# A change to a kernel

A Trainium2 kernel in raw Bass. Each change is traced through the code before it is run; then its result is given, and at the end why.

## The kernel

This version passes the check below. Parts that the changes do not touch are left out, as marked.

~~~python
from contextlib import ExitStack
import numpy as np
import concourse.bass as bass
from concourse import mybir
F32 = mybir.dt.float32
F32R = mybir.dt.float32r
I32 = mybir.dt.int32
ALU = mybir.AluOpType
ACT = mybir.ActivationFunctionType
AX = mybir.AxisListType
P = 128
N_NODES = 6250
# ... lines 13 to 15 left out
N_TILES = 50
N_PAD = N_TILES * P
LAST_TILE = N_NODES // P
PAIR = 2
UNITS = N_TILES // PAIR
UNROLL = 5
ROUNDS = UNITS // UNROLL
GAT_LAYERS, GAT_HEADS, GAT_DIM = 3, 4, 64
MIX_DIM = 32
GAT_ROW = D + GAT_HEADS
GAT_SUM = GAT_ROW + GAT_HEADS
LN_EPS = 1e-5
BIG = 2.0 ** 100
# ... lines 29 to 35 stand in the diff
SLOTS = 24
STEP_ROUNDS = STEPS_RUN // SLOTS
assert STEP_ROUNDS * SLOTS == STEPS_RUN
BLOCKS = -(-STEPS_RUN // P)
STEPS_PAD = BLOCKS * P
EDGE_WORDS = ["src", "dst", "prev", "next", "kind", "weight"]
class Count:
    def __init__(self, engine, sem):
        self.engine, self.sem, self.base, self.n = engine, sem, 0, 0
# ... lines 45 to 49 left out
        self.before, self.per = self.base + self.n, per
        self.base, self.n = self.before + i * per, 0
    def leave(self, trips):
        assert self.n == self.per, (self.n, self.per)
# ... lines 54 to 56 left out
class Space:
# ... lines 58 to 63 left out
    def sb(self, name, shape, dt=F32):
        return self.stack.enter_context(self.nc.sbuf_tensor(f"{self.tag}_{name}", shape, dt))
    def ps(self, name, shape, dt=F32):
        return self.stack.enter_context(self.nc.psum_tensor(f"{self.tag}_{name}", shape, dt))
    def sem(self, name):
        assert self.next <= LAST_SEM
        self.next += 1
        return self.stack.enter_context(self.nc.semaphore(f"{self.tag}_{name}", num=self.next - 1))
# ... lines 72 to 84 left out
def build_tables(nc, io, dram, keep, gathers):
    with ExitStack() as stack:
        sp_ = Space(nc, stack, "tab")
        sb, ps, sem = sp_.sb, sp_.ps, sp_.sem
        ident, iota_row = keep["ident"], keep["iota_row"]
        pad_int = sb("pad_int", [1, 4, P], I32)
        zeros = sb("zeros", [P, D])
# ... lines 92 to 128 left out
        before = sb("before", [P, N_TILES])
        has = sb("has", [P, N_TILES])
        position = sb("position", [P, N_TILES])
        bank = [ps(f"bank{i}", [P, 512]) for i in range(8)]
        s_pads, s_fill, s_consts, s_iota = sem("pads"), sem("fill"), sem("consts"), sem("iota")
# ... lines 134 to 153 left out
        with nc.Block() as block:
            @block.gpsimd
            def _(pool):
# ... lines 157 to 169 left out
                nc.gpsimd.iota(iota_int[:, :], [[1, P]], base=0, channel_multiplier=0).then_inc(s_iota, 1)
                pool.wait_ge(s_iota, 1)
# ... lines 172 to 186 left out
            def _(sp):
# ... lines 188 to 214 left out
                sp.dma_start(dram["x0"][N_NODES:N_NODES + rest // 2, :], zeros[0:rest // 2, :]).then_inc(s_fill, 16)
                sp.dma_start(dram["x0"][N_NODES + rest // 2:, :], zeros[0:rest - rest // 2, :]).then_inc(s_fill, 16)
# ... lines 217 to 232 left out
            def _(dve):
# ... lines 234 to 240 left out
                dve.wait_ge(s_iota, 1)
# ... lines 242 to 253 left out
                half = CHUNKS // 2
# ... lines 255 to 361 left out
            def _(pe):
                pe.wait_ge(s_path, 1)
                pe.wait_ge(s_consts, 1)
                half = CHUNKS // 2
# ... lines 366 to 383 left out
                nc.tensor.matmul(bank[7][:, 0:WINDOWS], ones[:, :], cross_row[:, 0:STEPS_RUN:WINDOW], start=True, stop=True).then_inc(s_psum, 1)
# ... lines 385 to 485 left out
        before, rounds_back = [q for q in range(s) if q % size == s % size], 0
# ... lines 487 to 494 left out
        bank, left, behind = self.place(name, u)
# ... lines 496 to 570 left out
class Projection:
    PE_BODY = [("turn", 0), ("project", 0)]
    def __init__(self, nc, space, io, dram, keep, gathers, layer, scores, banks):
        sb, sem = space.sb, space.sem
# ... lines 575 to 608 left out
    def turn_act(self, act, p):
        act.wait_ge(self.s_ht, p + 1)
        self.nc.scalar.copy(self.ht[:, p % UNROLL].rearrange("p a n -> p (a n)"), self.ring.bank("turn", p)[:, :]).then_inc(self.s_htc, 1)
    def project_pe(self, pe, p):
        u = p % UNROLL
        bank = self.ring.enter(pe, "project", p)
# ... lines 615 to 624 left out
    def project_act(self, act, p):
# ... lines 626 to 629 left out
        self.nc.scalar.copy(self.row[:, u, :, 0:D], self.ring.bank("project", p)[:, :].rearrange("p (i d) -> p i d", i=PAIR)).then_inc(self.s_row, 1)
# ... lines 631 to 670 left out
def gnn_input(nc, io, dram, keep, gathers, scores):
# ... lines 672 to 675 left out
    with ExitStack() as stack:
        space = Space(nc, stack, "gin")
        sb, sem = space.sb, space.sem
# ... lines 679 to 692 left out
        with nc.Block() as block:
# ... lines 694 to 764 left out
            def _(act):
                def part(name, g):
# ... lines 767 to 770 left out
                    for p in pairs_of(g):
                        if name == "turn0":
                            act.wait_ge(s_xt, p + 1)
                            nc.scalar.copy(xt[:, p % UNROLL].rearrange("p a n -> p (a n)"), ring.bank(name, p)[:, :]).then_inc(s_xtc, 1)
# ... lines 775 to 813 left out
        before = 0
# ... lines 815 to 844 left out
class Messages:
    GROUP = 8
    SETS = 3
    BANKS = 2
    def __init__(self, nc, space, keep, gathers, table, acc, first_group, n_groups):
        sb, sem = space.sb, space.sem
        assert n_groups % self.SETS == 0
        self.nc, self.keep, self.table, self.acc, self.first_step, self.n_groups = nc, keep, table, acc, first_group * self.GROUP, n_groups
        n = self.GROUP * self.SETS
        self.got = sb("got", [P, n, D])
        self.onehot = sb("onehot", [P, n, P])
        self.bank = [space.ps(f"m_bank{i}", [P, 512]) for i in range(self.BANKS)]
# ... lines 857 to 860 left out
        self.s_hot, self.s_sum, self.s_acc = (sem(f"m_{n}") for n in ("hot", "sum", "acc"))
# ... lines 862 to 870 left out
    def pool(self, pool):
        nc, G, S = self.nc, self.GROUP, self.SETS
        for k in range(self.n_groups):
            if k >= S and k * G < self.n_steps:
                pool.wait_ge(self.s_sum, (k + 1) * (G // 2))
# ... lines 876 to 884 left out
        self.nc.vector.tensor_scalar(self.onehot[:, self.slot(at, j), :], self.keep["iota_row"][:, :], self.keep["dst_tab"][:, k],
                                     self.keep["wt_tab"][:, k], ALU.is_equal, ALU.mult).then_inc(self.s_hot, 1)
    def start_dve(self, dve):
        dve.sem_inc(self.s_acc, 2 * self.BANKS)
        for j in range(self.GROUP):
            self.prepare((0, 0, 0), j)
    def pair_dve(self, dve, at, p):
# ... lines 892 to 898 left out
        dve.wait_ge(self.s_sum, self.number(at, G // 2, p + 1 + self.SETS * G // 2))
        for i in range(2):
            j = 2 * p + i
            dve.wait_ge(self.s_acc, self.number(at, G, j + 2 * self.BANKS))
            rows = self.acc[:, bass.ds(self.tiles[j], 1), :].rearrange("p t d -> p (t d)")
            nc.vector.tensor_tensor(rows, rows, self.bank[p % self.BANKS][:, i * D:(i + 1) * D], ALU.add).then_inc(self.s_acc, 1)
            self.prepare(next_group(at), j)
    def settle(self, dve, at, p):
        done = self.number(at, self.GROUP, 2 * p + 2)
        dve.wait_ge(self.s_acc, (self.n_steps if self.beyond(at, 2 * p) else done) + 2 * self.BANKS)
    def wait_all(self, engine):
        engine.wait_ge(self.s_acc, 2 * self.BANKS + self.n_steps)
    def start_pe(self, pe):
        pe.sem_inc(self.s_sum, self.SETS * self.GROUP // 2)
    def pair_pe(self, pe, at, p):
# ... lines 914 to 916 left out
        pe.wait_ge(self.s_acc, self.number(at, G, 2 * p + 2))
# ... lines 918 to 925 left out
        last.then_inc(self.s_sum, 1)
class MixSums:
# ... lines 928 to 931 left out
        sb, sem = space.sb, space.sem
        self.nc, self.keep, self.kv_sum, self.ones = nc, keep, kv_sum, ones
# ... lines 934 to 943 left out
        self.bank = [space.ps(f"side{i}", [P, 512]) for i in range(3)]
# ... lines 945 to 961 left out
        after = self.pair_no(it, c) + 1
# ... lines 963 to 971 left out
    def dve(self, dve, t, it, tags):
# ... lines 973 to 982 left out
        if name == "stats":
            dve.wait_ge(self.s_x, it[0] * 32 + (self.pair_no(it, t // WINDOW) + 1) * 16)
# ... lines 985 to 1012 left out
    def act(self, act, t, it, tags):
        nc, keep = self.nc, self.keep
# ... lines 1015 to 1019 left out
        elif name == "turn":
            act.wait_ge(self.s_xt, n)
            nc.scalar.copy(self.xt[:, :, :].rearrange("p a n -> p (a n)"), self.bank[0][:, :]).then_inc(self.s_xtc, 1)
# ... lines 1023 to 1069 left out
class MixPairs:
# ... lines 1071 to 1081 left out
        sb, sem = space.sb, space.sem
# ... lines 1083 to 1085 left out
        self.nc, self.keep, self.kv_sum, self.first_pair, self.n_pairs = nc, keep, kv_sum, first_pair, n_pairs
# ... lines 1087 to 1103 left out
        self.bank = [space.ps(f"side{i}", [P, 512]) for i in range(3)]
# ... lines 1105 to 1168 left out
    def dve(self, dve, t, it, tags):
        nc, s0, s1, s2 = self.nc, *self.bank
        for name in self.names(self.DVE_AT, t, tags):
# ... lines 1172 to 1202 left out
            elif name == "att":
                dve.wait_ge(self.s_num, n)
                dve.wait_ge(self.s_z, n)
                nc.vector.tensor_tensor(self.y[:, :, :].rearrange("p i (h d) -> p (i h) d", d=MIX_DIM),
                                        s1[:, :].rearrange("p (h d) -> p h d", d=MIX_DIM),
                                        self.z[:, :].unsqueeze(2).to_broadcast([P, PAIR * 8, MIX_DIM]), ALU.mult).then_inc(self.s_att, 1)
# ... lines 1209 to 1267 left out
    def act(self, act, t, it, tags):
        nc, s0, s1, s2 = self.nc, *self.bank
        for name in self.names(self.ACT_AT, t, tags):
# ... lines 1271 to 1275 left out
            elif name == "turn":
                act.wait_ge(self.s_xt, n)
                nc.scalar.copy(self.xt[:, :, :].rearrange("p a n -> p (a n)"), s0[:, :]).then_inc(self.s_xtc, 1)
# ... lines 1279 to 1281 left out
            elif name == "att_turn":
                act.wait_ge(self.s_att_t, n)
                nc.scalar.copy(self.xt[:, :, :].rearrange("p a n -> p (a n)"), s0[:, :]).then_inc(self.s_att_c, 1)
            elif name == "y1_turn":
                act.wait_ge(self.s_y1t, n)
                nc.scalar.copy(self.neg[:, :, :].rearrange("p a n -> p (a n)"), s0[:, :]).then_inc(self.s_y1c, 1)
# ... lines 1288 to 1366 left out
                if c == self.NF - 1:
                    last = nc.tensor.matmul(out, self.ones[:, :], self.one_row["b2"][:, :], start=False, stop=True)
                    if i == PAIR - 1:
                        last.then_inc(self.s_o2, 1)
def gat_messages(nc, io, dram, keep, gathers, layer, acc, side_of):
    W, H, B = WINDOW, GAT_HEADS, WINDOW_BUFS
# ... lines 1373 to 1385 stand in the diff
    DVE_AT = dict(zip((8, 11, 14, 17, 20, 23, 27), "ABCDEFG"))
    PE_AT = dict(zip((7, 10, 13, 16, 19, 24), "ABCDEF"))
    ACT_AT = dict(zip((20, 22), "EF"))
    with ExitStack() as stack:
# ... lines 1390 to 1402 stand in the diff
        rescale = sb("rescale", [P, H])
        ones = sb("ones", [1, P])
        bank = [space.ps(f"bank{i}", [P, 512]) for i in range(BANKS)]
        control = space.ps("control", [P, 512])
        C, CC = P, P + WH
        ROW, COL = control[0:1, C:C + WH], control[0:WH, CC:CC + 1]
        spread_w = control[:, CC + 1:CC + 1 + 2 * WH + H]
        side = side_of(space, ones)
        stage, rest = side.stage[:, :, :], side.rest[:, :, :, :].rearrange("p j i d -> p (j i d)")
        starts = [(stage[:, 6 + k, :] if k < 2 else rest[:, 0:2 * P]).rearrange("p (j e) -> p j e", j=2) for k in range(3)]
# ... lines 1413 to 1419 stand in the diff
        for place, n in enumerate(gathered):
            gathers.count([place], n)
        s_blocks = space.sems("s_block", 3)
        s_spread_dve, s_d_last, s_d_row, s_d_chain, s_d_col, s_d_spread, s_d_turn, s_d_edge = (
            sem(n) for n in ("s_spread_dve", "s_d_last", "s_d_row", "s_d_chain", "s_d_col", "s_d_spread",
                             "s_d_turn", "s_d_edge"))
# ... lines 1426 to 1429 left out
        names = ("s_hot", "s_scaled", "s_sum", "s_acc", "s_zero", "s_dve", "s_e", "s_et", "s_fwd", "s_fwd_row",
                 "s_chain", "s_carry", "s_back", "s_back_row", "s_back_chain", "s_back_carry", "s_fall", "s_factor", "s_diff", "s_exp",
                 "s_last", "s_turn", "s_weights", "s_rescale", "s_rescaled", "s_used", "s_turns")
        (s_hot, s_scaled, s_sum, s_acc, s_zero, s_dve, s_e, s_et, s_fwd, s_fwd_row, s_chain, s_carry, s_back, s_back_row,
# ... lines 1434 to 1437 left out
        AHEAD = B * W
# ... lines 1439 to 1442 left out
        def beyond(w, i):
            return isinstance(w[0], int) and number(w) * W + i >= STEPS
        ON_DVE = [n for n in range(LAST_STEPS, STEPS) if n % 3 == 2 and n % W >= SCALE_AHEAD]
        def on_dve(w, i):
            return isinstance(w[0], int) and number(w) * W + i in ON_DVE
        phases = side.phases(ITERATIONS)
        def program(engine, softmax_part, sum_step, at, side_part, loop=True):
            def iteration(it, tags, last):
                for c in range(B):
                    v, w = (it[0], it[1] * B + c), (it[0], it[1] * B + c + 1)
                    for i in range(W):
# ... lines 1454 to 1467 left out
        with nc.Block() as block:
            @block.gpsimd
            def _(pool):
                for k in range(WINDOWS * GROUPS):
                    place = k % (B * GROUPS)
                    for j in range(GROUP):
# ... lines 1474 to 1476 left out
                        if n == W:
                            pool.wait_ge(s_d_edge, BLOCKS)
                        if n >= AHEAD and n % RELEASE == 0:
                            pool.wait_ge(s_sum, n + RELEASE)
                        nc.gpsimd.indirect_dma_start(
                            out=got[:, place // GROUPS, place % GROUPS * GROUP + j, 0:GAT_ROW], out_offset=None,
                            in_=dram["feat"][layer % 2],
                            in_offset=bass.IndirectOffsetOnAxis(ap=keep["src_tab"][:, k * GROUP + j:k * GROUP + j + 1], axis=0)
                        ).then_inc(s_got[place][0], 16)
            @block.sync
            def _(sp):
# ... lines 1488 to 1495 left out
                def flags_in(w):
                    b = w[1] % B
                    sp.wait_ge(s_used, w[0] * B + (w[1] + 1))
                    sp.dma_start(flags[:, b].rearrange("k f e -> k (f e)"), flag_rows[bass.ds(w[0] * (B * WH) + w[1] * WH, WH), :]).then_inc(s_flags[b], 16)
                    sp.dma_start(resets[:, b, :, :].rearrange("o f k -> o f k"),
                                 dram["resets"][:, bass.ds(w[0] * (B * W) + w[1] * W, W)].unsqueeze(0)).then_inc(s_flags[b], 16)
# ... lines 1502 to 1514 left out
                        with sp.Fori(0, count) as r:
                            iteration((r, start), tags)
            @block.vector
            def _(dve):
                dve.sem_inc(s_acc, BANKS)
                dve.sem_inc(s_used, B)
# ... lines 1521 to 1527 stand in the diff
                    for h in range(H):
                        last = nc.vector.tensor_tensor_scan(d_step[k % 3][:, :, h], starts[k % 3][:, 0, :], d_step[k % 3][:, :, h], -BIG, ALU.add, ALU.max)
                    last.then_inc(s_d_last, 1)
                scan(0)
                for k in range(BLOCKS):
                    dve.wait_ge(s_d_row, k + 1)
# ... lines 1534 to 1545 left out
                dve.wait_ge(s_d_edge, BLOCKS)
                dve.wait_ge(s_zero, 2)
# ... lines 1548 to 1551 left out
                def softmax_part(name, w):
                    n, b = number(w) + 1, w[1] % B
                    if name == "A":
                        c.base, c.n = number(w) * PER, 0
                        for place in range(b * GROUPS, (b + 1) * GROUPS):
                            sem_got, had = s_got[place]
                            dve.wait_ge(sem_got, min(loaded(w, 16 * GROUP), 16 * gathered[place]) + had)
                        c.done(nc.vector.tensor_tensor(e[:, :, :], got[:, b, :, D:GAT_ROW], d_edge[:, bass.ds(number(w) * W, W), :], ALU.add))
                        nc.vector.scalar_tensor_tensor(e[:, :, :], e[:, :, :], 0.2, e[:, :, :], ALU.mult, ALU.max).then_inc(s_e, 1)
                    elif name == "B":
                        dve.wait_ge(s_et, n)
                        dve.wait_ge(s_flags[b], loaded(w, 32))
                        c.done(nc.vector.tensor_tensor(seg[:, :], control[0:WH, 0:P], flags[:, b, 4, :], ALU.add))
                        nc.vector.tensor_tensor_scan(seg[:, :], flags[:, b, 0, :], seg[:, :], -BIG, ALU.add, ALU.max).then_inc(s_fwd, 1)
# ... lines 1566 to 1571 left out
                    elif name == "D":
# ... lines 1573 to 1575 left out
                        nc.vector.tensor_tensor_scan(top[:, ::-1], flags[:, b, 1, ::-1], seg[:, ::-1], -BIG, ALU.add, ALU.max).then_inc(s_back, 1)
                    elif name == "E":
                        dve.wait_ge(s_back_row, n)
                        for h in range(H):
                            last = nc.vector.tensor_tensor_scan(chain[:, 1, W - 1::-1, h], resets[:, b, 1, ::-1], control[0:1, C + WH - H + h::-H][:, 0:W],
# ... lines 1581 to 1585 left out
                        c.done(nc.vector.tensor_copy(chain[:, 0, 0, :], chain[:, 0, W, :]))
                    elif name == "F":
                        dve.wait_ge(s_back_carry, n)
                        c.done(nc.vector.tensor_copy(carry[:, 1:2], COL))
                        c.done(nc.vector.scalar_tensor_tensor(top[:, :], flags[:, b, 3, :], carry[:, 1:2], top[:, :], ALU.add, ALU.max))
                        c.done(nc.vector.tensor_tensor(weight[:, :], control[0:WH, 0:P], top[:, :], ALU.subtract))
                        nc.vector.tensor_scalar(weight[:, :], weight[:, :], 0.0, None, ALU.min).then_inc(s_diff, 1)
                        nc.vector.scalar_tensor_tensor(last_top[:, :], flags[:, b, 1, :], -1.0 / BIG, top[:, :], ALU.mult, ALU.mult).then_inc(s_last, 1)
                        dve.wait_ge(s_last, n)
                        dve.sem_inc(s_used, 1)
                    else:
                        assert c.n == PER
                        dve.wait_ge(s_turn, n)
                        nc.vector.tensor_copy(got[:, b, :, D:].rearrange("p k (j h) -> p j k h", j=2),
                                              spread_w[:, 0:2 * WH].rearrange("p (j k h) -> p j k h", j=2, h=H)).then_inc(s_weights, 1)
                        nc.vector.tensor_scalar(rescale[:, :], spread_w[:, 2 * WH:2 * WH + H], -1.0, keep["cross"][:, bass.ds(number(w), 1)],
                                                ALU.add, ALU.mult).then_inc(s_rescale, 1)
                def sum_step(v, i):
                    n = number(v) * W + i
                    def rows(m, cols):
                        return acc[:, bass.ds(tiles[m], 1), cols].rearrange("p t d -> p (t d)")
                    def tiles_of(m):
                        _, loaded_tiles = nc.values_load_multi_w_load_instructions(
                            keep["tile_row"][0:1, m:m + TILES_AT_ONCE], engines=[mybir.EngineType.DVE], min_val=0, max_val=LAST_TILE,
                            skip_runtime_bounds_check_because="build_tables keeps tiles at most LAST_TILE")
                        tiles.update(zip(range(m, m + TILES_AT_ONCE), loaded_tiles))
                    def add(j):
# ... lines 1613 to 1620 stand in the diff
                        del tiles[m]
                    def hot(g):
# ... lines 1623 to 1633 stand in the diff
                        dve.wait_ge(s_acc, n + BANKS)
                        f = rows(n, slice(0, D)).rearrange("p (h d) -> p h d", h=H)
                        nc.vector.scalar_tensor_tensor(f, rescale[:, :].unsqueeze(2).to_broadcast([P, H, GAT_DIM]), 1.0, f, ALU.add, ALU.mult)
                        s = rows(n, slice(D, GAT_ROW))
                        nc.vector.scalar_tensor_tensor(s, rescale[:, :], 1.0, s, ALU.add, ALU.mult).then_inc(s_rescaled, 1)
                    if i % TILES_AT_ONCE == TILES_AT_ONCE // 2 and n + TILES_AT_ONCE // 2 < STEPS:
                        tiles_of(n + TILES_AT_ONCE // 2)
                    if i % GROUP == GROUP // 2 and number(v) * W + (i // GROUP + 1) * GROUP < STEPS:
                        hot(i // GROUP + 1)
                    if i + SCALE_AHEAD < W and on_dve(v, i + SCALE_AHEAD):
                        dve.wait_ge(s_weights, number(v) + 1)
                        b, k = v[1] % B, i + SCALE_AHEAD
                        heads = got[:, b, k, 0:D].rearrange("p (h d) -> p h d", h=H)
                        nc.vector.tensor_tensor(heads, heads, got[:, b, k, D:GAT_ROW].unsqueeze(2).to_broadcast([P, H, GAT_DIM]),
# ... lines 1648 to 1655 stand in the diff
                            add(j)
                program(dve, softmax_part, sum_step, DVE_AT, side.dve, loop=False)
                side.end_dve(dve)
            @block.scalar
            def _(act):
                def softmax_part(name, w):
# ... lines 1662 to 1665 left out
                    else:
                        act.wait_ge(s_diff, n)
                        nc.scalar.activation(weight[:, :], weight[:, :], ACT.Exp).then_inc(s_exp, 1)
                def sum_step(v, i):
                    b = v[1] % B
                    if beyond(v, i) or on_dve(v, i):
                        return
                    if i == 0:
                        act.wait_ge(s_weights, number(v) + 1)
                    for h in range(H):
                        rows = got[:, b, i, h * GAT_DIM:(h + 1) * GAT_DIM]
# ... lines 1677 to 1687 stand in the diff
            def _(pe):
                def softmax_part(name, w):
                    n = number(w) + 1
                    if name == "A":
                        pe.wait_ge(s_e, n)
                        nc.tensor.transpose(control[0:WH, 0:P], e[:, :, :].rearrange("p k h -> p (k h)"), ident[:, :]).then_inc(s_et, 1)
                    elif name == "B":
                        pe.wait_ge(s_fwd, n)
                        nc.tensor.transpose(ROW, seg[:, P - 1:P], ident[0:WH, 0:WH]).then_inc(s_fwd_row, 1)
                    elif name == "C":
                        pe.wait_ge(s_chain, n)
                        pe.sem_inc(s_turns, 1)
                        nc.tensor.transpose(COL, chain[:, 0, 0:W, :].rearrange("o k h -> o (k h)"), ident[0:1, 0:1]).then_inc(s_carry, 1)
                    elif name == "D":
                        pe.wait_ge(s_back, n)
                        nc.tensor.transpose(ROW, top[:, 0:1], ident[0:WH, 0:WH]).then_inc(s_back_row, 1)
# ... lines 1704 to 1707 left out
                    else:
                        pe.wait_ge(s_factor, n)
                        pe.wait_ge(s_last, n)
                        nc.tensor.matmul(spread_w[:, 2 * WH:2 * WH + H], ones[:, :], fall[:, :], start=True, stop=True)
                        nc.tensor.transpose(spread_w[:, WH:2 * WH], last_top[:, :], ident[0:WH, 0:WH])
                        pe.wait_ge(s_exp, n)
                        nc.tensor.transpose(spread_w[:, 0:WH], weight[:, :], ident[0:WH, 0:WH]).then_inc(s_turn, 1)
                def sum_step(v, i):
                    n = number(v) * W + i
                    if beyond(v, i):
                        return
                    if i % GROUP == 0:
                        pe.wait_ge(s_hot, number(v) * GROUPS + (i // GROUP + 1))
                    if on_dve(v, i):
                        pe.wait_ge(s_scaled_dve, ON_DVE.index(n) + 1)
                    elif isinstance(v[0], int):
# ... lines 1724 to 1731 stand in the diff
                for k in range(BLOCKS):
                    pe.wait_ge(s_d_last, k + 1)
                    if k:
                        pe.wait_ge(s_d_chain, k)
                    nc.tensor.transpose(bank_c[0:H, 0:P], d_step[k % 3][:, P - 1, :], ident[:, :]).then_inc(s_d_row, 1)
                    if k:
                        pe.wait_ge(s_d_spread, k)
                        if k >= 2:
                            pe.wait_ge(s_d_edge, k - 1)
                        for h in range(H):
                            last = nc.tensor.transpose(bank_e[:, h * P:(h + 1) * P], d_step[(k - 1) % 3][:, :, h], ident[:, :])
# ... lines 1743 to 1746 left out
                pe.wait_ge(s_d_edge, BLOCKS - 1)
                for h in range(H):
                    last = nc.tensor.transpose(bank_e[:, h * P:(h + 1) * P], d_step[(BLOCKS - 1) % 3][:, :, h], ident[:, :])
# ... lines 1750 to 1752 left out
def gat_finish(nc, io, dram, keep, gathers, layer, scores, acc, last_layer):
    H = GAT_HEADS
# ... lines 1755 to 1757 left out
    with ExitStack() as stack:
        space = Space(nc, stack, f"gf{layer}")
        sb, sem = space.sb, space.sem
# ... lines 1761 to 1763 left out
        e_self, e_top, of_edges, of_self, den = (sb(n, [P, N_TILES, H]) for n in ("e_self", "e_top", "of_edges", "of_self", "den"))
# ... lines 1765 to 1917 left out
def linear_attention_sums(nc, io, dram, keep, cfg, kv_sum, messages_of=None):
    with ExitStack() as stack:
        space = Space(nc, stack, cfg["tag"] + "a")
        sb, sem = space.sb, space.sem
# ... lines 1922 to 1930 left out
        bank = [space.ps(f"bank{u}", [P, 512]) for u in range(6)]
# ... lines 1932 to 1934 left out
        (s_w, s_added, s_xn, s_xt, s_xtc, s_k, s_kb, s_neg, s_exp, s_phi, s_v, s_vb, s_va, s_kv, s_zero, s_turn, s_turned) = (
            sem(n) for n in ("s_w", "s_added", "s_xn", "s_xt", "s_xtc", "s_k", "s_kb", "s_neg", "s_exp", "s_phi", "s_v", "s_vb",
                             "s_va", "s_kv", "s_zero", "s_turn", "s_turned"))
# ... lines 1938 to 1943 left out
        def run(engine, part, pace=None):
# ... lines 1945 to 1954 left out
        with nc.Block() as block:
# ... lines 1956 to 1969 left out
            def _(dve):
# ... lines 1971 to 1976 left out
                nc.vector.memset(kv_sum[:, :, :], 0.0).then_inc(s_zero, 1)
                dve.wait_ge(s_zero, 1)
# ... lines 1979 to 2021 left out
            def _(act):
                if turned:
                    for j in range(4):
                        act.wait_ge(s_turn, j + 1)
                        w, a = (wk, wv)[j // 2], j % 2
                        nc.scalar.copy(w[:, :, a * P:(a + 1) * P], bank[j][:, 0:2 * P].rearrange("p (k n) -> p k n", k=HALVES)).then_inc(s_turned, 1)
                def part(name, r):
                    for u, n in slots(r):
                        if name == "norm":
                            ln.root(nc, u, n)
                        elif name == "turn":
                            act.wait_ge(s_xt, n + UNROLL)
                            nc.scalar.copy(xt[:, u].rearrange("p a n -> p (a n)"), ring.bank(name, u)[:, :]).then_inc(s_xtc, 1)
# ... lines 2035 to 2088 left out
def linear_attention_and_messages(nc, io, dram, keep, gathers, kv_sum, acc, first_group):
# ... lines 2090 to 2094 left out
    with ExitStack() as stack:
        space = Space(nc, stack, "mix1b")
        sb, sem = space.sb, space.sem
# ... lines 2098 to 2145 left out
        with nc.Block() as block:
            @block.sync
            def _(sp):
# ... lines 2149 to 2157 left out
                sp.dma_start(pair_rows(cfg["out"]), acc[:, :, :]).then_inc(s_sent, 16)
# ... lines 2159 to 2163 left out
            def _(dve):
# ... lines 2165 to 2174 left out
                def part(name, r):
# ... lines 2176 to 2197 left out
                    elif name == "num":
                        for u, n in pace.slots(r):
                            dve.wait_ge(s_num, n)
                            dve.wait_ge(s_z, n)
                            nc.vector.tensor_tensor(by_head(y[:, u]), by_head(node_rows(name, u)),
                                                    z[:, u, :].unsqueeze(2).to_broadcast([P, PAIR * 8, MIX_DIM]), ALU.mult).then_inc(s_att, 1)
# ... lines 2204 to 2246 left out
            def _(act):
                for s in (s_xtc, s_pos, s_y1c, s_ffc):
                    act.sem_inc(s, UNROLL)
                for j in range(6):
                    w, a = (wq, w1, w2)[j // 2], j % 2
                    act.wait_ge(s_turn, j + 1)
                    nc.scalar.copy(w[:, :, a * P:(a + 1) * P], banks[j][:, 0:2 * P].rearrange("p (k n) -> p k n", k=HALVES)).then_inc(s_turned, 1)
                def part(name, r):
                    for u, n in slots(r):
                        if name == "norm":
                            ln0.root(nc, u, n)
                        elif name == "turn":
                            act.wait_ge(s_xt, n)
                            nc.scalar.copy(xt[:, u].rearrange("p a n -> p (a n)"), ring.bank(name, u)[:, :]).then_inc(s_xtc, 1)
# ... lines 2261 to 2270 left out
                        elif name == "y1_turn":
                            act.wait_ge(s_y1t, n)
                            nc.scalar.copy(y1t[:, u].rearrange("p a n -> p (a n)"), ring.bank(name, u)[:, :]).then_inc(s_y1c, 1)
# ... lines 2274 to 2345 left out
class LogitProduct:
    H, G = 8, 64
    J = INNER // P
    def __init__(self, space, io, logit):
        sb, sem, J = space.sb, space.sem, self.J
# ... lines 2351 to 2360 left out
        self.weight = io["L1_ffn_W_x"].rearrange("(a p) n -> p a n", p=P)
# ... lines 2362 to 2367 left out
    def load_weight(self, sp):
        sp.dma_start(self.w_x[:, :, :], self.weight).then_inc(self.s_w, 16)
# ... lines 2370 to 2397 left out
    def scaled(self, nc, dve, bank):
        H, G = self.H, self.G
# ... lines 2400 to 2419 left out
def relation_features(nc, io, dram, keep, acc, logit):
    B, SUB = 8, 32
    FIRST, LAST = ["norm", "turn"], [f"unit{u}" for u in range(UNROLL)]
    BODY = [("unit0", 0), ("norm", 1)] + [(f"unit{u}", 0) for u in range(1, UNROLL)] + [("turn", 1)]
    BANKS = 4
    with ExitStack() as stack:
        space = Space(nc, stack, "rel")
        sb, sem = space.sb, space.sem
# ... lines 2428 to 2431 left out
        bank = [space.ps(f"bank{u}", [P, 512]) for u in range(BANKS)]
        ln = Normalise(space, "ln", keep["eps"])
        s_x, s_sent = space.sems("s_x", UNROLL), space.sems("s_sent", UNROLL)
        s_w, s_free, s_xn, s_xt, s_xtc, s_mm, s_out, s_zero, s_tab = (
            sem(n) for n in ("s_w", "s_free", "s_xn", "s_xt", "s_xtc", "s_mm", "s_out", "s_zero", "s_tab"))
# ... lines 2437 to 2444 left out
        with nc.Block() as block:
            @block.sync
            def _(sp):
                product.load_weight(sp)
                def part(name, r):
                    for u, n in slots(r):
                        if name == "load":
                            sp.wait_ge(s_xt, n)
                            rows = pair_at(r, u)
                            sp.dma_start(acc[:, rows, :], tiles[:, rows, :]).then_inc(s_x[u], 16)
                        elif name == "store":
                            sp.wait_ge(s_out, piece_no(r, u, len(pieces) - 1) + BANKS)
# ... lines 2457 to 2463 left out
                sp.wait_ge(s_zero, 1)
                weight = io["L1_gnn_weight"].rearrange("r (b i o) -> b i r o", b=B, i=SUB)
                for b in range(B):
                    lo = (b % 4) * SUB
                    sp.dma_start(w[lo:lo + SUB, b // 4, :, lo:lo + SUB], weight[b]).then_inc(s_w, 16)
# ... lines 2469 to 2481 left out
            def _(dve):
                dve.sem_inc(s_xn, UNROLL)
                product.clear(nc)
                nc.vector.memset(w[:, :, :, :], 0.0).then_inc(s_zero, 1)
                product.turned(nc, dve, bank)
                def part(name, r):
                    if name == "norm":
# ... lines 2489 to 2495 left out
                        for u, n in slots(r):
                            dve.wait_ge(s_xt, n)
                            ln.scale(nc, u, n, x[:, u], acc[:, pair_at(r, u), :]).then_inc(s_xn, 1)
# ... lines 2499 to 2501 left out
            def _(act):
                act.sem_inc(s_out, BANKS)
                act.sem_inc(s_xtc, UNROLL)
                def part(name, r):
                    for u, n in slots(r):
                        if name == "norm":
                            ln.root(nc, u, n)
                        elif name == "turn":
                            act.wait_ge(s_xt, n + UNROLL)
                            nc.scalar.copy(xt[:, u].rearrange("p a n -> p (a n)"), ring.bank(name, u)[:, :]).then_inc(s_xtc, 1)
                        elif name == f"unit{u}":
                            act.wait_ge(s_free, n)
                            for p, (i, a, g) in enumerate(pieces):
                                act.wait_ge(s_mm, piece_no(r, u, p))
                                nc.scalar.copy(out[:, u, i, 4 * g:4 * g + 4, a * P:(a + 1) * P],
                                               bank[p % BANKS][:, :].rearrange("p (r o) -> p r o", r=4)).then_inc(s_out, 1)
                rounds(act, part, FIRST, BODY, LAST)
            @block.tensor
            def _(pe):
# ... lines 2521 to 2535 left out
                pe.wait_ge(s_out, piece_no((ROUNDS - 1, 0), UNROLL - 1, len(pieces) - 1) + BANKS)
# ... lines 2537 to 2543 left out
def expert_mixture(nc, io, dram, keep):
    E = MOE_E
    EPS = 1e-3
    QUAD = 2 * PAIR
# ... lines 2548 to 2550 left out
    with ExitStack() as stack:
        space = Space(nc, stack, "moe")
        sb, sem = space.sb, space.sem
# ... lines 2554 to 2573 left out
        top = sb("top", [P, QUAD])
# ... lines 2575 to 2605 left out
        with nc.Block() as block:
# ... lines 2607 to 2633 left out
            def _(dve):
# ... lines 2635 to 2677 left out
                def gates(n, s, size):
# ... lines 2679 to 2683 left out
                    nc.vector.tensor_tensor(rows, rows, top[:, 0:size].unsqueeze(2).to_broadcast([P, size, E]), ALU.subtract).then_inc(s_logit, 1)
# ... lines 2685 to 2688 left out
                    nc.vector.tensor_tensor(rows, rows, top[:, 0:size].unsqueeze(2).to_broadcast([P, size, E]), ALU.mult).then_inc(s_gate, 1)
# ... lines 2690 to 2698 left out
                def gather_expert(n_acc, s, e, size):
# ... lines 2700 to 2703 left out
                    last.then_inc(s_acc, 1)
                    dve.wait_ge(s_acc, n_acc + 1)
# ... lines 2706 to 2728 left out
                dve.sem_inc(s_acc, 1)
# ... lines 2730 to 2787 left out
            def _(pe):
# ... lines 2789 to 2809 left out
                def unit(n, s, m, last_unit, size=QUAD):
# ... lines 2811 to 2816 left out
                    for e in range(E + 2):
# ... lines 2818 to 2838 left out
                        if e >= 2:
                            pe.wait_ge(s_cut2, m + (e - 1))
                            pe.wait_ge(s_acc, m + (e - 1))
# ... lines 2842 to 2852 left out
def slice_attention(nc, io, dram, keep, logit, out):
    J = INNER // P
    with ExitStack() as stack:
        space = Space(nc, stack, "ffn")
        sb = space.sb
# ... lines 2858 to 2865 left out
def slice_weights(nc, io, dram, keep, logit, tokens, slice_t, sums):
    H, G = 8, 64
    J = INNER // P
    U = UNROLL
    ALL, HEAD, REST = range(U), range(3), range(3, U)
    with ExitStack() as stack:
        space = Space(nc, stack, "slw")
        sb, sem = space.sb, space.sem
# ... lines 2874 to 2879 left out
        top = sb("top", [P, U, PAIR, H])
        den = sb("den", [P, U, PAIR, H])
        nothing = sb("nothing", [P, P])
        sum_bank = [space.ps(f"sum_bank{a}", [P, 512]) for a in range(HALVES)]
        bank = [space.ps(f"bank{u}", [P, 512]) for u in range(U)]
# ... lines 2885 to 2887 left out
        s_w, s_zero, s_ones, s_xn, s_xt, s_xtc, s_copied, s_sums = (
            sem(n) for n in ("s_w", "s_zero", "s_ones", "s_xn", "s_xt", "s_xtc", "s_copied", "s_sums"))
# ... lines 2890 to 2904 left out
        with nc.Block() as block:
            @block.sync
            def _(sp):
# ... lines 2908 to 2912 left out
                sp.wait_ge(s_zero, 1)
# ... lines 2914 to 2919 left out
            def _(dve):
# ... lines 2921 to 2927 left out
                last.then_inc(s_zero, 1)
                def part(name, r):
# ... lines 2930 to 2940 left out
                    elif name in ("logit0", "logit1"):
# ... lines 2942 to 2945 left out
                        for u, n in slots(r):
                            dve.wait_ge(s_lb[i], n + U)
                            nc.vector.tensor_reduce(top[:, u, i], heads(sw[:, u, i]), AX.X, ALU.max).then_inc(s_mx[i], 1)
                        for u, n in slots(r):
                            dve.wait_ge(s_mx[i], n)
                            nc.vector.tensor_tensor(heads(sw[:, u, i]), heads(sw[:, u, i]), by_head(top[:, u, i]), ALU.subtract).then_inc(s_sub[i], 1)
# ... lines 2952 to 2975 left out
            def _(act):
# ... lines 2977 to 2980 left out
                def part(name, r, chosen=ALL):
                    for u, n in [slots(r)[k] for k in chosen]:
                        if name == "norm":
                            ln.root(nc, u, n)
                        elif name == "turn":
                            act.wait_ge(s_xt, n)
                            nc.scalar.copy(xt[:, u].rearrange("p a n -> p (a n)"), bank[u][:, :]).then_inc(s_xtc, 1)
# ... lines 2988 to 2991 left out
                        elif name in ("sum0", "sum1"):
                            i = int(name[-1])
                            act.wait_ge(s_swt[i], n + U)
                            nc.scalar.copy(slice_t[:, tile_at(r, u, i), :].rearrange("p t n -> p (t n)"), turn_bank[:, :]).then_inc(s_swtc[i], 1)
                        elif name == "copy":
                            act.wait_ge(s_xn, n + U)
                            act.wait_ge(s_swt[1], n)
                            nc.scalar.copy(xs[:, u, :, 0:D - 1], xn[:, u, :, 0:D - 1]).then_inc(s_copied, 1)
# ... lines 3000 to 3066 left out
def slice_tokens(nc, keep, tokens, sums, spread):
    G = DH = 64
    J = INNER // P
    with ExitStack() as stack:
        space = Space(nc, stack, "slt")
        sb, sem = space.sb, space.sem
# ... lines 3073 to 3081 left out
        top = sb("top", [P, J])
        value_out = sb("value_out", [P, J, D])
        bank = [space.ps(f"bank{i}", [P, 512]) for i in range(8)]
# ... lines 3085 to 3089 left out
        with nc.Block() as block:
            @block.vector
            def _(dve):
                c = Count(dve, s_dve)
                nc.vector.tensor_copy(last_row[:, :], keep["ident"][:, P - 1:P].to_broadcast([P, P])).then_inc(s_last, 1)
# ... lines 3095 to 3174 left out
def slice_output(nc, io, dram, slice_t, spread, out):
    J = INNER // P
    with ExitStack() as stack:
        space = Space(nc, stack, "slo")
        sb, sem = space.sb, space.sem
# ... lines 3180 to 3182 left out
        bank = [space.ps(f"bank{u}", [P, 512]) for u in range(UNROLL)]
# ... lines 3184 to 3188 left out
        with nc.Block() as block:
# ... lines 3190 to 3226 left out
            def _(act):
                with act.Fori(0, ROUNDS) as r:
                    for u, n in slots((r, 0)):
                        act.wait_ge(s_mm, n)
                        nc.scalar.copy(lhs[:, u], slice_t[:, pair_at((r, 0), u), :]).then_inc(s_lhs, 1)
# ... lines 3232 to 3263 left out
        sb = Space(nc, stack, "keep").sb
        keep = {"ident": sb("ident", [P, P]), "iota_row": sb("iota_row", [P, P]),
                "src_tab": sb("src_tab", [P, STEPS_PAD], I32), "dst_tab": sb("dst_tab", [P, STEPS_PAD]),
                "eps": sb("eps", [P, 1]), "mask": sb("mask", [P, N_TILES]), "same_head": sb("same_head", [P, P]),
                "head_of": sb("head_of", [P, P // MIX_DIM]), "tile_row": sb("tile_row", [1, STEPS_PAD], I32),
                "first_pos": sb("first_pos", [P, N_TILES], I32), "cross": sb("cross", [P, WINDOWS]),
                "absent": sb("absent", [P, N_TILES])}
# ... lines 3271 to 3292 left out
def relation_layer(nc, io, dram, keep, gathers, logit):
    with ExitStack() as stack:
        sb = Space(nc, stack, "layer1").sb
        acc = sb("acc", [P, N_TILES, D])
        kv_sum = sb("kv_sum", [P, HALVES, P + 1])
        keep = keep | {"rel_tab": sb("rel_tab", [P, STEPS_PAD], I32), "wt_tab": sb("wt_tab", [P, STEPS_PAD])}
# ... lines 3299 to 3304 left out
def graph_attention(nc, io, dram, keep, gathers, layer, scores, side_of):
    with ExitStack() as stack:
        acc = Space(nc, stack, f"gat{layer}").sb("acc", [P, N_TILES, GAT_SUM])
# ... lines 3308 to 3322 left out
~~~

## The check

Each version is built for the chip and then run in the instruction-level simulator with its race detector on. The run must end, and the outputs must be finite and agree with the reference within bounds. A version can fail by a data race, a semaphore race, a deadlock, NaN or inf, wrong values, a read of memory that it has not written, or a refusal by the build. The simulator fills memory that was never written with NaN and refuses most reads of bytes that still belong to an earlier tile.

## Change 1, to the kernel above

~~~diff
--- before.py
+++ after.py
@@ -29,7 +29,7 @@
 OUT_OF_RANGE = 1 << 20
 CHUNKS = -(-N_EDGES // P)
 STEPS = CHUNKS + LAST_TILE
-WINDOW = 28
+WINDOW = 30
 WINDOW_BUFS = 2
 WINDOWS = -(-STEPS // (WINDOW * WINDOW_BUFS)) * WINDOW_BUFS
 STEPS_RUN = WINDOWS * WINDOW
@@ -1373,13 +1373,13 @@
     ITERATIONS = WINDOWS // B
     assert ITERATIONS * B == WINDOWS
     WH = W * H
-    GROUP = 7
+    GROUP = 5
     GROUPS = W // GROUP
     HOTS = 2 * GROUP
-    BANKS = 4
+    BANKS = 3
     LAG = 4
-    TILES_AT_ONCE = 4
-    assert W % GROUP == 0 and GROUPS % 2 == 0 and W % BANKS == 0 and LAG % 2 == 0 and W % TILES_AT_ONCE == 0
+    TILES_AT_ONCE = 6
+    assert W % GROUP == 0 and GROUPS % 2 == 0 and W % BANKS == 0 and W % TILES_AT_ONCE == 0
     SCALE_AHEAD = 3
     LAST_STEPS = STEPS // W * W - W + 8
     RELEASE = 2
@@ -1390,13 +1390,14 @@
         space = Space(nc, stack, f"gm{layer}")
         sb, sem = space.sb, space.sem
         got = sb("got", [P, B, W, GAT_SUM])
-        d_edge = sb("d_edge", [P, STEPS_PAD, H])
+        d_edge = sb("d_edge", [P, STEPS_RUN, H])
         d_carry = sb("d_carry", [P, H])
         flags = sb("flags", [WH, B, 5, P])
         resets = sb("resets", [1, B, 2, W])
         onehot = sb("onehot", [P, HOTS, P])
         e = sb("e", [P, W, H])
-        seg, top, weight, last_top = (sb(n, [WH, P]) for n in ("seg", "top", "weight", "last_top"))
+        seg, top, weight = (sb(n, [WH, P]) for n in ("seg", "top", "weight"))
+        last_top = seg
         chain = sb("chain", [1, 2, W + 1, H])
         carry = sb("carry", [WH, 2])
         fall = sb("fall", [1, H])
@@ -1413,7 +1414,9 @@
         start_row = rest[0:H, 2 * P:5 * P].rearrange("o (k e) -> o k e", k=3)
         d_chain = rest[0:H, 5 * P:6 * P + 1]
         bank_e, bank_c, bank_w = side.bank
-        zeros = sb("zeros", [P, GAT_SUM])
+        zeros = onehot[:, 0:3, :].rearrange("p a n -> p (a n)")[:, 0:GAT_SUM]
+        iota = space.ps("iota", [P, 512])[:, 0:P]
+        s_iota = sem("s_iota")
         d_step = [stage[:, 2 * k:2 * k + 2, :].rearrange("p a n -> p (a n)").rearrange("p (e q) -> p e q", q=H) for k in range(3)]
         s_got = gathers.start(range(B * GROUPS))
         gathered = [sum(n < STEPS and n // GROUP % (B * GROUPS) == place for n in range(STEPS_RUN)) for place in range(B * GROUPS)]
@@ -1521,7 +1524,8 @@
                 nc.vector.memset(chain[:, :, :, :], -BIG)
                 nc.vector.memset(d_chain[:, :], -BIG)
                 nc.vector.memset(ones[:, :], 1.0)
-                nc.vector.memset(zeros[:, :], 0.0).then_inc(s_zero, 1)
+                nc.vector.memset(zeros, 0.0).then_inc(s_zero, 1)
+                nc.vector.tensor_copy(iota, keep["iota_row"][:, :]).then_inc(s_iota, 1)
                 dve.wait_ge(s_zero, 1)
                 def scan(k):
                     dve.wait_ge(s_blocks[k % 3], (k // 3 + 1) * 64)
@@ -1613,8 +1617,7 @@
                         m = number(v) * W + j
                         if m >= STEPS:
                             return
-                        if j % 2 == 0:
-                            dve.wait_ge(s_sum, m + (2 + AHEAD))
+                        dve.wait_ge(s_sum, m + (1 + AHEAD))
                         dve.wait_ge(s_acc, m + BANKS)
                         a = rows(m, slice(0, GAT_SUM))
                         nc.vector.tensor_tensor(a, a, bank[j % BANKS][:, 0:GAT_SUM], ALU.add).then_inc(s_acc, 1)
@@ -1623,11 +1626,12 @@
                         m = number(v) * W + g * GROUP
                         dve.wait_ge(s_sum, m + (GROUP + AHEAD - HOTS))
                         half = g % 2 * GROUP
-                        nc.vector.tensor_tensor(onehot[:, half:half + GROUP, :], keep["iota_row"][:, :].unsqueeze(1).to_broadcast([P, GROUP, P]),
+                        nc.vector.tensor_tensor(onehot[:, half:half + GROUP, :], iota.unsqueeze(1).to_broadcast([P, GROUP, P]),
                                                 keep["dst_tab"][:, m:m + GROUP].unsqueeze(2).to_broadcast([P, GROUP, P]),
                                                 ALU.is_equal).then_inc(s_hot, 1)
                     if n == 0:
                         tiles_of(0)
+                        dve.wait_ge(s_iota, 1)
                         hot(0)
                     if i == 0:
                         dve.wait_ge(s_rescale, number(v) + 1)
@@ -1648,8 +1652,7 @@
                                                 ALU.mult).then_inc(s_scaled_dve, 1)
                     if i == LAG:
                         dve.wait_ge(s_rescaled, number(v) + 1)
-                    if i > LAG and i % 2 == 1:
-                        add(i - LAG - 1)
+                    if i >= LAG:
                         add(i - LAG)
                     if i == W - 1:
                         for j in range(W - LAG, W):
@@ -1677,11 +1680,12 @@
                         last = nc.scalar.activation(rows, rows, ACT.Copy, scale=got[:, b, i, D + h:D + h + 1])
                     last.then_inc(s_scaled, 1)
                 act.wait_ge(s_zero, 1)
-                nc.scalar.copy(acc[:, :, :], zeros[:, :].unsqueeze(1).to_broadcast([P, N_TILES, GAT_SUM])).then_inc(s_zero, 1)
+                nc.scalar.copy(acc[:, :, :], zeros.unsqueeze(1).to_broadcast([P, N_TILES, GAT_SUM])).then_inc(s_zero, 1)
                 for k in range(BLOCKS):
                     act.wait_ge(s_d_turn, k + 1)
-                    nc.scalar.copy(d_edge[:, k * P:(k + 1) * P, :].rearrange("p k h -> p h k"),
-                                   bank_e[:, :].rearrange("p (h k) -> p h k", h=H)).then_inc(s_d_edge, 1)
+                    there = min(P, STEPS_RUN - k * P)
+                    nc.scalar.copy(d_edge[:, k * P:k * P + there, :].rearrange("p k h -> p h k"),
+                                   bank_e[:, :].rearrange("p (h k) -> p h k", h=H)[:, :, 0:there]).then_inc(s_d_edge, 1)
                 side.start_act(act)
                 program(act, softmax_part, sum_step, ACT_AT, side.act)
             @block.tensor
@@ -1724,8 +1728,7 @@
                         pe.wait_ge(s_scaled, n + 1 - sum(m < n for m in ON_DVE))
                     else:
                         pe.wait_ge(s_scaled, n + 1)
-                    if i % 2 == 0:
-                        pe.wait_ge(s_acc, n + 2)
+                    pe.wait_ge(s_acc, n + 1)
                     nc.tensor.matmul(bank[i % BANKS][:, 0:GAT_SUM], onehot[:, i % HOTS, :], got[:, v[1] % B, i, :],
                                      start=True, stop=True).then_inc(s_sum, 1)
                 pe.sem_inc(s_sum, AHEAD)
~~~

### Trace

1. Hunks in order.
- `WINDOW` 28 to 30: `WINDOWS`, `STEPS_RUN`, `BLOCKS`, every `W`-shaped tile.
- `GROUP` 5, `BANKS` 3, `TILES_AT_ONCE` 6: `onehot`, accumulation banks, tile-index loads.
- `d_edge` shrinks to `STEPS_RUN`; `last_top` becomes `seg`.
- `zeros` becomes a view of `onehot`; new PSUM `iota` and semaphore `s_iota`.
- `memset(zeros)`, plus a copy into `iota`.
- `add` waits singly; `hot` reads `iota`; `dve.wait_ge(s_iota, 1)` is added.
- One add per step from `LAG`.
- ACT copies `there` columns of each block.
- PE waits `s_acc` at every step.

2. Do the global counts still fit? `N_EDGES` is not printed. The old assertion makes `STEPS_RUN` a multiple of 168; the new one needs a multiple of 120. For about 100000 edges, `CHUNKS` is 782, `STEPS` 830, and both versions give 840: 30 windows of 28 before, 28 windows of 30 now. 840 = 35*24 satisfies the `SLOTS` assertion. `BLOCKS` is 7 and `STEPS_PAD` 896. This size is an assumption, used for the numbers below.

3. Shapes: `WH` = 120, within 128 partitions. In `control`, ROW is columns 128 to 247, COL is 248, and `spread_w` runs from 249 to 249+244 = 493, within one 512-column bank. The reversed ROW slice starts at 244+h and after 29 steps of -4 ends at 128+h. Good. `GROUPS` = 6 is even, 30 divides by 3 and by 6, and the largest key in the AT tables is 27.

4. PSUM: 3 accumulation banks, `control`, `iota` and three side banks make 8, as 4+1+3 did. `tensor_copy(iota, ...)` is a float32 VectorE write, which is legal. `hot` has one PSUM tensor input, `iota`, and one SBUF input, which keeps the PSUM page's limit of one. No printed line of another engine touches the `iota` bank.

5. SBUF per partition: `got` grows by 4*264*4 = 4224 bytes; `e` by 32, `chain` by 64, `resets` by 32. `d_edge` falls by 56*16 = 896, `onehot` by 4*512 = 2048, `last_top` by 512, `zeros` by 1056, `cross` by 8. The net is -168 bytes, so no growth. One more semaphore, and 12 gather places against 8, depend on pools that are left out.

6. Is `zeros` overwritten before ACT has read it? The view is 384 columns cut to 264, over one-hot slots 0 to 2. The memset raises `s_zero` to 1 and ACT waits for 1, copies into `acc` and raises it to 2. VectorE's `dve.wait_ge(s_zero, 2)` stands before the main program, where `hot(0)` first writes `onehot`. The reuse is ordered. `s_iota` gets its one increment from the copy, and `hot(0)` follows the wait for it. Every later `hot` follows that one.

7. Does `last_top = seg` destroy live data? Part B writes `seg`; PE transposes its last column; part D reads it into `top`. Part E waits `s_back_row`, which PE raises only after `s_back`, so D's read is complete before F writes. F writes `seg` from `flags` and `top`, neither aliased. PE's B transpose precedes its D transpose in order, so `s_back_row` covers that reader too. PE's F part waits `s_last` and transposes, then `s_turn`. VectorE's G waits `s_turn` at step 27, before the next window's B at 11. No printed F input needs old `seg`. Part C is left out but stands before F.

8. Accumulation banks. `s_acc` starts at 3. Matmuls 0, 1, 2 need 1, 2, 3 and go. Matmul 3 needs 4, thus add 0, the last reader of bank 0. In general matmul n needs add n-3, exactly the user of bank n%3. Add m waits `s_sum` m+61, met once matmul m has ended since the base is 60, and `s_acc` m+3, met by all earlier adds. At n = 30 bank 0 repeats after 27: still correct. The dropped parity test is replaced on both sides.

9. Adds per window: i = 4 to 29 gives j = 0 to 25, then `range(W - LAG, W)` gives 26 to 29. All 30 occur once. `s_rescaled` is waited at i = 4 before add(0).

10. One-hot halves. `hot(g)` waits m+5+60-10 = m+55, so matmuls through m-6 are done; these are the last users of that half. Slot i%10 matches `g % 2 * GROUP`. At i = 2, 7, 27 it prepares groups 1, 2 and 6, the last being the next window's first, half 0. PE's `s_hot` count is number*6 + group + 1, matching.

11. Can fewer banks close a cycle? At VectorE step i before its add, adds through i-5 are done, so PE can pass matmul i-2. `hot(2)` at 7 needs matmul 4; `hot(6)` at 27 needs 24, allowed through 25. B at 11 needs PE step 7; G at 27 needs PE step 24. PE F needs VectorE's F at 23, whose preceding adds need matmuls through 18 only; ACT at 22 has scaled these. At i = 29, add 26 frees matmul 29. No printed cycle. A side part on VectorE at t waiting for PE at t-1 would have less slack for even t than before; the side tables are left out.

12. Tile indices: `tiles_of(0)` loads 0 to 5; i = 3 loads 6 to 11; i = 27 loads 30 to 35, in time for the next window's rescale row. The last needed load ends below 896. Live values peak at 13 (5 to 17 at i = 9) against 10; the register limit is not shown.

13. Gathers: place k%12 maps to two windows of six groups. For n at least 60 and even, the wait n+2 means matmul n-59 is done, freeing both slots n and n+1. In window 27, slots 20 to 29 keep window 25's finite rows, and the `gathered` minimum caps the wait.

14. `d_edge`: block 6 has `there` = 72, filling columns 768 to 839; the last window reads 810 to 839. Output and input of the copy are both [P, 4, 72].

15. Tail: `LAST_STEPS` = 810-30+8 = 788, inside windows 26 and 27, the last iteration (780 to 839), so `ON_DVE` is met only there. VectorE scales i+3 ahead, before PE's step is needed.

16. Weighing: no printed line fails. The riskiest new access is F's write of `last_top` over `seg`, closed by `dve.wait_ge(s_back_row, n)` before it and `dve.wait_ge(s_turn, n)` after it. What remains is unseen: the side schedule at 60 steps per iteration, register and semaphore room. A pass is forecast.

Verdict before the run: it passes the check (chance of passing: 77 in 100).

### Result

The version passed the check. It also gave the right result on a Trainium2 chip.

## Why change 1 passed

A near version failed with a data race:

~~~text
PsumBankConflict: PSUM bank conflict (core 0): PE WRITE(gm0_bank3) and the earlier DVE READ(gm0_bank3) both use PSUM bank 3, partitions 0-31, and nothing orders them: the earlier instruction is DVE instruction #782 and engine PE is only synchronized with DVE instructions through #777.
Prior Instruction I-6251 : DVE TensorTensor wait:S[gm0_s_sum]>=56 out=[dt.float32@gm0_onehot_set+896:[[1792, 128], [1, 896]]] in=[dt.float32@gm0_bank3_set+384:[[512, 128], [0, 7], [1, 128]], dt.float32@keep_dst_tab_set+7:[[896, 128], [1, 7], [0, 128]]] op=AluOpType.is_equal  update:S[gm0_s_hot]++1
[cut]
~~~

From that version to this one (the hunks that bear on the fault; 7 others are left out):

~~~diff
--- before.py
+++ after.py
@@ -1374,11 +1374,11 @@
     assert ITERATIONS * B == WINDOWS
     WH = W * H
-    GROUP = 7
+    GROUP = 5
     GROUPS = W // GROUP
     HOTS = 2 * GROUP
-    BANKS = 4
+    BANKS = 3
     LAG = 4
-    TILES_AT_ONCE = 4
-    assert W % GROUP == 0 and GROUPS % 2 == 0 and W % BANKS == 0 and LAG % 2 == 0 and W % TILES_AT_ONCE == 0
+    TILES_AT_ONCE = 6
+    assert W % GROUP == 0 and GROUPS % 2 == 0 and W % BANKS == 0 and W % TILES_AT_ONCE == 0
     SCALE_AHEAD = 3
     LAST_STEPS = STEPS // W * W - W + 8
@@ -1414,6 +1415,6 @@
         d_chain = rest[0:H, 5 * P:6 * P + 1]
         bank_e, bank_c, bank_w = side.bank
-        zeros = sb("zeros", [P, GAT_SUM])
-        iota = bank[BANKS - 1][:, 512 - P:512]
+        zeros = onehot[:, 0:3, :].rearrange("p a n -> p (a n)")[:, 0:GAT_SUM]
+        iota = space.ps("iota", [P, 512])[:, 0:P]
         s_iota = sem("s_iota")
         d_step = [stage[:, 2 * k:2 * k + 2, :].rearrange("p a n -> p (a n)").rearrange("p (e q) -> p e q", q=H) for k in range(3)]
@@ -1729,6 +1729,5 @@
                     else:
                         pe.wait_ge(s_scaled, n + 1)
-                    if i % 2 == 0:
-                        pe.wait_ge(s_acc, n + 2)
+                    pe.wait_ge(s_acc, n + 1)
                     nc.tensor.matmul(bank[i % BANKS][:, 0:GAT_SUM], onehot[:, i % HOTS, :], got[:, v[1] % B, i, :],
                                      start=True, stop=True).then_inc(s_sum, 1)
~~~

The place most likely to break is the new PSUM operand `iota`, which VectorE reads in every `hot`. The line `iota = space.ps("iota", [P, 512])[:, 0:P]` gives it a bank of its own. `BANKS = 3` frees the bank: three accumulation banks, `control`, `iota` and three side banks make eight. After the VectorE copy, no printed line of another engine touches it.

The near version had `iota = bank[BANKS - 1][:, 512 - P:512]` with `BANKS = 4`, columns 384 to 511 of bank 3. The matmuls write columns 0 to 263 of that bank, so the bytes are disjoint but the bank is shared. The message names the read: I-6251, waiting `s_sum` >= 56, which is `hot(1)`, since 7 + 7 + 56 - 14 = 56. The PE write is likely matmul 3: it has no `s_acc` wait of its own, the wait for 4 before matmul 2 is met by the initial 4, and the `s_hot` wait before matmul 0 covers only `hot(0)`. Nothing orders it after `hot(1)`.

The rule comes from the PSUM page and the message: two engines must be ordered per bank and quadrant, whatever the columns. The accumulation banks stay ordered by `pe.wait_ge(s_acc, n + 1)` with `s_acc` starting at 3: matmul 3 needs 4, hence add 0.

The trace in hindsight. The forecast was right. Step 4 decided it, with a separate `iota` bank and a total of 8; step 8 closed the remaining banks. 

Step 2 guessed the edge count. The `dst_tab` width of 896 in the message fixes `BLOCKS` at 7, and with the multiple of 168 it fixes the near version at 840. The value `STEPS` 830, used in steps 13 and 15, stays a guess.

Steps 5, 7, 11 and 12 left space, part C, the side schedule and registers to unseen lines. The result settles that this build has room and that this run ends; it does not show the slack.

To carry over. When a constant read by VectorE moves into PSUM, check that no other engine uses its bank without an ordering wait, even at disjoint columns. When a bank is freed for it, recount the accumulation waits from the new starting value.
